# A change to a kernel

A Trainium2 kernel in raw Bass. Each change is traced through the code before it is run; then its result is given, and at the end why.

## The kernel

This version passes the check below. Parts that the changes do not touch are left out, as marked.

~~~python
from contextlib import ExitStack
import concourse.bass as bass
from concourse import mybir
P = 128
ALU = mybir.AluOpType
ACT = mybir.ActivationFunctionType
ET = mybir.EngineType
F32 = mybir.dt.float32
I32 = mybir.dt.int32
U16 = mybir.dt.uint16
EPS = 1e-5
ds = bass.ds
BATCH = 4
SLOTS = 64
GROUPS = SLOTS // BATCH
ONEHOTS = 8
EAS = 8
BEHIND = 4
SUMS = 3
XG = 13
BANKS = 4
WORDS = 8
MWORDS = 9
REC_U = 4
def gnn_kernel(nc, a, out):
    N, D = a["x"].shape
    E = a["src"].shape[0]
    T = -(-N // P)
    LAST = N - (T - 1) * P
    NP = T * P
    DH = D // P
    W = D + 1
    B = -(-E // P)
    KT = -(-B // P)
    KLAST = B - (KT - 1) * P
    NAT = KT * P
    PAIRS = -(-(B + T) // (2 * BATCH)) * (2 * BATCH)
    HALF = PAIRS // 2
    QB = PAIRS // BATCH
    GB = -(-B // BATCH)
    TT = T + 1
    PAD = T * P
    assert DH == 2 and HALF <= 512 and PAD > N and SLOTS >= T + 3 + 2 * BATCH
    assert WORDS == 2 * BATCH and SLOTS * W < 1 << 16 and B < 1 << 16 and SLOTS & (SLOTS - 1) == BANKS & (BANKS - 1) == 0
    sums = [nc.dram_tensor(f"sums_by_src{j}", (NP + P, D), F32).ap() for j in range(SUMS)]
    rec_u_dram = nc.dram_tensor("records_put_in_order", (KT * P * P, REC_U), I32).ap()
    table = {k: nc.dram_tensor(f"table_{k}", (NP, D), F32).ap() for k in ("g0", "g1", "g2", "x3")}
    table["x"] = a["x"]
    with ExitStack() as ctx:
        def sb(name, shape, dt=F32):
            return ctx.enter_context(nc.sbuf_tensor(name, shape, dt))
        sems = {}
        def sm(name):
            if name not in sems:
                sems[name] = ctx.enter_context(nc.semaphore(name))
            return sems[name]
        acc4 = ctx.enter_context(nc.psum_tensor("acc4", [P, BANKS * 512], F32))
        high = ctx.enter_context(nc.psum_tensor("high", [P, (8 - BANKS) * 512], F32))
        bank = [acc4[:, i * 512:(i + 1) * 512] for i in range(BANKS)] + [high[:, i * 512:(i + 1) * 512] for i in range(8 - BANKS)]
        X = sb("X", [P, T * D])
        H = sb("H", [P, T * D])
# ... lines 62 to 70 left out
        onehot = sb("onehot", [P, ONEHOTS, P])
        wt = {k: sb(f"wt_{k}", [P, DH, D]) for k in "abcd"}
        iota_row = sb("iota_row", [P, P])
        ident = sb("ident", [P, P])
        below, upto = X[:, T * D - 2 * P:T * D - P], X[:, T * D - P:T * D]
        ones = sb("ones", [P, P])
        bias = sb("bias", [P, 3, D])
        stats = sb("stats", [P, DH, T * 6])
# ... lines 79 to 97 left out
        EA = E1[:, 0:EAS * D].rearrange("p (s d) -> p s d", d=D)
# ... lines 99 to 102 left out
        def nat(i, dt=F32):
            part = H[:, i * NAT:(i + 1) * NAT]
            return part if dt == F32 else part.bitcast(dt)
        dstf, srcf, w_n = (nat(i) for i in range(3))
        src_i, dst_i, next_i = (nat(i, I32) for i in range(3, 6))
# ... lines 108 to 117 left out
        scr = {"dst": {"b": X[:, 0:PAIRS], "oh": X[:, PAIRS:2 * PAIRS], "t": X[:, 2 * PAIRS:3 * PAIRS], "sel": sel}}
        assert KT * PAIRS <= 7 * NAT and 13 * NAT + 512 <= T * D
        pre = [X[:, (3 + KT) * PAIRS + i * NAT:(3 + KT) * PAIRS + (i + 1) * NAT] for i in range(3)]
        assert (3 + KT) * PAIRS + 3 * NAT + 2 * P <= T * D
        stage_rec = ring[:, 0:16 * REC_U].bitcast(I32).rearrange("p (s w) -> p s w", w=REC_U)
        stage_rec_f = ring[:, 0:16 * REC_U].rearrange("p (s w) -> p s w", w=REC_U)
        stage_idx = ring[:, 16 * REC_U:16 * REC_U + 16].bitcast(I32)
        XR = ring[:, 0:T * D]
        wnat = ring[:, T * D:T * D + 4 * DH * D].rearrange("p (q h d) -> p q h d", q=4, h=DH)
        TMP0 = T * D + 4 * DH * D
        NTMP = (SLOTS * W - TMP0) // D
        assert NTMP >= 6
        def tmp(i):
            return ring[:, TMP0 + i * D:TMP0 + (i + 1) * D]
        aT0 = [tmp(0), tmp(1)]
        dg = [tmp(2)[:, 0:P], tmp(2)[:, P:2 * P]]
        c_bc = [tmp(3)[:, 0:P], tmp(3)[:, P:2 * P], tmp(4)[:, 0:P], tmp(4)[:, P:2 * P]]
        zero = tmp(6)
        assert NTMP >= 7
        diag, eqw, cT = (ring[:, i * 2 * BATCH * P:(i + 1) * 2 * BATCH * P].rearrange("p (s j) -> p s j", j=P) for i in range(3))
        rows_at = 3 * 2 * BATCH * P
        rows = ring[:, rows_at:rows_at + 4 * BATCH * D].rearrange("p (s d) -> p s d", d=D)
        GT = 4
        part = ring[:, 0:2 * SUMS * GT * D].rearrange("p (h j c) -> p h j c", j=SUMS, c=GT * D)
        assert 2 * SUMS * GT * D <= T * D
        assert rows_at + 4 * BATCH * D <= T * D
        def buf4(i):
            return [ring[:, (4 * i + j) * D:(4 * i + j + 1) * D] for j in range(4)]
        aT, gA, gB, hT, mT = (buf4(i) for i in range(5))
        Z = ring[:, 20 * D:20 * D + 8 * D]
        block = ctx.enter_context(nc.Block())
        def tile(buf, t):
            return buf[:, t * D:(t + 1) * D]
        def chunk(buf, h):
            return buf[:, h * P:(h + 1) * P]
        AGGS = [("dst", "x"), ("src", "y"), ("dst", "g0"), ("dst", "g1"), ("dst", "g2"), ("dst", "x3")]
        def landing(n, k):
            n -= n > 1
            size = lambda kk: min(BATCH, B - kk * BATCH)
            g = k % GROUPS
            each = sum(size(kk) for kk in range(g, GB, GROUPS))
            return sm(f"gathered{g}"), 16 * (n * each + sum(size(kk) for kk in range(g, k + 1, GROUPS)))
        def before_stage(n):
            return n - (n > 1)
        def written(name):
            return sm(f"written_{name}"), 16 * T
        @block.sync
        def _(sp):
            def load(dst, src, sem):
                sp.dma_start(dst, src).then_inc(sem, 16)
            def by_blocks(dst, src, skip, sem):
                v = dst.rearrange("p (j e) -> p j e", j=KT)
                full = (KT - 1) * P * P
                load(v[:, 0:KT - 1, :], src[skip:skip + full].rearrange("(j p e) -> p j e", p=P, e=P), sem)
                rows = (E - skip - full) // P
                at = skip + full + rows * P
                load(v[0:rows, KT - 1, :], src[skip + full:at].rearrange("(p e) -> p e", e=P), sem)
                load(v[rows:rows + 1, KT - 1, 0:E - at], src[at:E].rearrange("(p e) -> p e", p=1), sem)
            def columns(i, name):
                with nc.allow_non_contiguous_dma(reason="256 words"):
                    load(pcol[:, i, :], a[name].rearrange("(h p) -> p h", p=P), sm("cols_in"))
            def row(to, name, sem):
                load(to, a[name].rearrange("(o d) -> o d", o=1).to_broadcast((P, D)), sem)
            def weights(k, name):
                load(wt[k][:, :, :], a[name].rearrange("(h k) n -> k h n", k=P), sm("weights_in"))
            def free_slots(n, k):
                if 0 <= k < GB - GROUPS:
                    last_pair = sp.value_load(need[AGGS[n][0]][0:1, k:k + 1], min_val=1, max_val=PAIRS + 1)
                    sp.wait_ge(sm(f"summed{n}"), last_pair)
                    sp.sem_inc(sm("freed"), 1)
            def relay(n):
                for k in range(GB):
                    sp.wait_ge(*landing(n, k))
                    sp.sem_inc(sm(f"landed{n}"), min(BATCH, B - k * BATCH))
                    if k == BEHIND and n == 0:
                        sp.wait_ge(sm("tables_done"), n + 1)
                    free_slots(n, k - BEHIND)
            def store_table(name, src, ready, base=0):
                for t in range(T):
                    sp.wait_ge(ready, base + t + 1)
                    sp.dma_start(table[name][t * P:(t + 1) * P, :], src(t)).then_inc(sm(f"written_{name}"), 16)
            sp.wait_ge(sm("fills"), 1)
            by_blocks(dst_i, a["dst"], 0, sm("dst_in"))
            by_blocks(next_i, a["dst"], 1, sm("dst_in"))
            by_blocks(src_i, a["src"], 0, sm("src_in"))
            by_blocks(w_n, a["edge_weight"], 0, sm("src_in"))
            sp.wait_ge(sm("dst_in"), 96)
            sp.wait_ge(sm("src_in"), 96)
            sp.wait_ge(sm("disorder_known"), 1)
            disorder = sp.value_load(unsorted[0:1, 0:1], min_val=0, max_val=E)
            with sp.If(disorder > 0):
                sp.wait_ge(sm("put_in_order"), 1)
                with nc.allow_non_contiguous_dma(reason="a word of each record"):
                    for f, to in enumerate((dst_i, src_i, w_n.bitcast(I32))):
                        for j in range(KT):
                            sp.dma_start(to[:, j * P:(j + 1) * P],
                                         rec_u_dram[j * P * P:(j + 1) * P * P, f:f + 1].rearrange("(p e) w -> p (e w)", p=P))\
                              .then_inc(sm("taken_back"), 16)
                    sp.wait_ge(sm("idx_ready"), 1)
                    for b in range(0, B, 32):
                        n = min(32, B - b)
                        sp.dma_start(idx["dst"][:, b:b + n],
                                     rec_u_dram[b * P:(b + n) * P, 1:2].rearrange("(b e) w -> e (b w)", e=P))\
                          .then_inc(sm("taken_back"), 16)
                sp.wait_ge(sm("taken_back"), 16 * (KT * 3 + -(-B // 32)))
            sp.sem_inc(sm("edges_ready"), 1)
            for i, name in enumerate(("b1", "g1", "beta1", "br", "b2", "g2", "beta2")):
                columns(i, "L0_gnn_" + name)
            relay(0)
            sp.wait_ge(sm("summed0"), PAIRS + 1)
            sp.wait_ge(sm("xr_free"), 1)
            for q, name in enumerate(("L0_gnn_w1", "L0_gnn_wr", "L0_gnn_wroot", "L0_gnn_w2")):
                load(wnat[:, q, :, :], a[name].rearrange("(h o) k -> o h k", o=P), sm("wnat_in"))
            for t in range(T):
                n = min(P, N - t * P)
                load(tile(XR, t)[0:n, :], a["x"][t * P:t * P + n, :], sm(f"x_in{t // XG}"))
            sp.wait_ge(sm("conv_weights"), 1)
            weights("c", "L1_gnn_W")
            row(bias[:, 1, :], "L1_gnn_b", sm("b_in"))
            for j in range(SUMS):
                sp.dma_start(sums[j][0:NP, :].rearrange("(p t) d -> p t d", t=T),
                             zero.unsqueeze(1).to_broadcast((P, T, D))).then_inc(sm("sums_in0"), 16)
            sp.wait_ge(sm("y_product"), T)
            weights("a", "L2_gnn_W1")
            weights("b", "L2_gnn_W2")
            weights("c", "L2_gnn_W3")
            sp.wait_ge(sm("seed_rows"), T)
            sp.wait_ge(sm("z_shifted"), T)
            for i in range(3):
                row(bias[:, i, :], f"L2_gnn_b{i + 1}", sm("b_in"))
            for j in range(SUMS):
                sp.wait_ge(sm(f"added{j}"), 16 * len(range(j, B, SUMS)))
            for g in range(-(-T // GT)):
                t0, t1 = g * GT, min(T, (g + 1) * GT)
                if g >= 2:
                    sp.wait_ge(sm("sum_kept"), g - 1)
                for j in range(SUMS):
                    load(part[:, g % 2, j, 0:(t1 - t0) * D],
                         sums[j][0:NP, :].rearrange("(p t) d -> p (t d)", t=T)[:, t0 * D:t1 * D], sm(f"sums_in{g % 2}"))
            store_table("g0", lambda t: tile(H, t), sm("ln1_own"))
# ... lines 258 to 262 left out
            for q, name in enumerate(("L3_gnn_W1", "L3_gnn_W2")):
                load(wnat3[:, q, :, :], a[name].rearrange("(h o) k -> o h k", o=P), sm("weights_in"))
            for i, name in enumerate(("b1", "bn1_gamma", "bn1_beta", "bn1_mean", "bn1_var")):
                columns(i, "L3_gnn_" + name)
# ... lines 267 to 272 left out
            with sp.If(disorder == 0):
                for k in range(GB):
                    if k >= 2:
                        sp.wait_ge(sm("landed5"), (k - 1) * BATCH)
                    for b in range(k * BATCH, min(B, (k + 1) * BATCH)):
                        n = min(P, E - b * P)
                        sp.dma_start(EA[0:n, b % EAS, :], a["edge_attr_256"][b * P:b * P + n, :])\
                          .then_inc(sm(f"ea_in{k % 2}"), 16)
# ... lines 281 to 297 left out
            def link(ins, chain="pool_chain"):
                chains[chain] += 1
                ins.then_inc(sm(chain), 1)
                pool.wait_ge(sm(chain), chains[chain])
# ... lines 302 to 412 left out
        def _(pe):
            def turn(to, src):
                for h in range(DH):
                    last = pe.transpose(chunk(to, h), chunk(src, h), ident[:, :])
                return last
            def to_features(to, pairs, more=()):
                for o in range(DH):
                    steps = [(wk[:, k, o * P:(o + 1) * P], chunk(val, k)) for wk, val in pairs for k in range(DH)]
                    steps += [(chunk(row_, o), val) for row_, val in more]
                    for i, (wk, val) in enumerate(steps):
                        last = pe.matmul(chunk(to, o), wk, val, start=(i == 0), stop=(i == len(steps) - 1))
                return last
            def to_nodes(to, wk, val):
                for k in range(DH):
                    last = pe.matmul(to[:, 0:D], chunk(val, k), wk[:, k, :], start=(k == 0), stop=(k == DH - 1))
                return last
            def one(to, w_, v, start=True, stop=True):
                return pe.matmul(to, w_, v, start=start, stop=stop, skip_group_check=True)
            def tile_starts(k, which):
                c = cols[which]
                pe.wait_ge(sm("counted"), k + 1)
                one(bank[6][:, 0:TT], below[:, :], cnt_d[:, 0:TT], True, False)
                one(bank[6][:, 0:TT], ones[:, :], cnt[:, 0:TT], False, True)
                one(bank[7][0:TT, 0:1], cnt[:, 0:TT], ones[:, 0:1])
                one(bank[7][0:TT, 1:2], cnt[:, 1:TT + 1], ones[:, 0:1]).then_inc(sm("starts_mm"), 1)
            def tile_pairs(k, which):
                nb = cols[which][0:TT, 3:4]
                pe.wait_ge(sm("blocks_known"), k + 1)
                one(bank[7][0:TT, 0:1], below[0:TT, 0:TT], nb)
                one(bank[7][0:TT, 1:2], upto[0:TT, 0:TT], nb)
                one(bank[7][0:1, 2:2 + TT], nb, upto[0:TT, 0:TT]).then_inc(sm("pairs_mm"), 1)
            def pair_tables(k, which, vals):
# ... lines 445 to 460 left out
                for i in range(2):
                    last = one(bank[2][0:1, i * P:(i + 1) * P], need_cols[:, i:i + 1], ident[:, :])
                last.then_inc(sm("need_mm"), 1)
            def turn_edges(src, banks):
                for j in range(KT):
                    n = P if j < KT - 1 else KLAST
                    last = pe.transpose(bank[banks[j // 4]][:, j % 4 * P:j % 4 * P + n], src[0:n, j * P:(j + 1) * P],
                                        ident[0:n, 0:n])
                return last
            def arm(n):
                for i in range(BANKS):
                    for c in range(3):
                        last = one(bank[i][:, c * P:(c + 1) * P], ones[:, :], ident[:, :], start=(c == 0))
                last.then_inc(sm("armed"), 1)
                pe.sem_inc(sm(f"summed{n}"), 1)
            def sum_pairs(n, between=None):
                which, name = AGGS[n]
                width = W if n == 0 else D
                for q in range(QB):
                    if between is not None:
                        between(q)
                    _, words = nc.values_load_multi_w_load_instructions(
                        prow[which][0:1, WORDS * q:WORDS * (q + 1)], engines=[ET.PE], min_val=0, max_val=(SLOTS - 1) * W,
                        skip_runtime_bounds_check_because="made of clamped numbers")
                    pe.wait_ge(sm("onehot_ready"), before_stage(n) * QB + q + 1)
                    for j in range(BATCH):
                        slot = nc.s_assert_within(words[j], 0, (SLOTS - 1) * W,
                                                  skip_runtime_bounds_check_because="a block's number modulo the ring")
                        to = nc.s_assert_within(words[BATCH + j], 0, (BANKS - 1) * 512,
                                                skip_runtime_bounds_check_because="a tile's number modulo the banks")
                        pe.matmul(acc4[:, ds(to, width)], onehot[:, (q * BATCH + j) % ONEHOTS, :], ring[:, ds(slot, width)],
                                  start=False, stop=True, skip_group_check=True).then_inc(sm(f"summed{n}"), 1)
            pe.wait_ge(sm("constants"), 1)
            pe.wait_ge(sm("turnable"), 1)
            turn_edges(srcf, (4, 5)).then_inc(sm("idx_turned"), 1)
            pe.wait_ge(sm("constants"), 2)
            pe.wait_ge(sm("disorder_counted"), 1)
            one(bank[7][:, 0:1], ones[:, :], dcol[:, :]).then_inc(sm("disorder_mm"), 1)
            tile_starts(0, "dst")
            tile_pairs(0, "dst")
            pe.wait_ge(sm("idx_ready"), 1)
            pe.wait_ge(sm("turnable"), 2)
            pair_tables(0, "dst", [dstf, srcf, w_n])
            pe.wait_ge(sm("tables_done"), 1)
            arm(0)
            def rows_of_pairs(q):
                if q == 160:
                    pe.wait_ge(sm("rows_known"), 1)
                    turn_edges(first, (4, 5)).then_inc(sm("rows_mm"), 1)
            sum_pairs(0, rows_of_pairs)
            pe.wait_ge(sm("evicted0"), T)
            pe.wait_ge(sm("wnat_in"), 64)
            for q in range(4):
                for k in range(DH):
                    for o in range(DH):
                        last = pe.transpose(bank[4 + q][:, k * D + o * P:k * D + (o + 1) * P],
                                            wnat[:, q, o, k * P:(k + 1) * P], ident[:, :])
                last.then_inc(sm("w_turned"), 1)
            for i in range(T + 1):
                if i < T:
                    if i % XG == 0:
                        pe.wait_ge(sm(f"x_in{i // XG}"), 16 * min(XG, T - i))
                    if i >= 2:
                        pe.wait_ge(sm("y_xT"), i - 1)
                    turn(bank[i % 2], tile(XR, i)).then_inc(sm("y_turned"), 1)
                if i >= 1:
                    t = i - 1
                    pe.wait_ge(sm("w_copied"), 4)
                    pe.wait_ge(sm("y_xT"), t + 1)
                    if t >= 2:
                        pe.wait_ge(sm("y_stats"), t - 1)
                    to_features(bank[2 + t % 2], [(wt["a"], tile(H, t))]).then_inc(sm("y_mm"), 1)
            pe.wait_ge(sm("bn1"), 1)
            for h in range(DH):
                one(bank[6][:, 0:D], c_bc[h], wt["b"][:, h, :], h == 0, h == DH - 1)
            for o in range(DH):
                for h in range(DH):
                    last = one(bank[7][:, o:o + 1], wt["c"][:, h, o * P:(o + 1) * P], bn_s[:, 3, h:h + 1], h == 0, h == DH - 1)
            last.then_inc(sm("conv_mm"), 1)
            pe.wait_ge(sm("bn1"), 2)
            for i, w_ in enumerate("bc"):
                for k in range(DH):
                    for h in range(DH):
                        last = one(bank[4 + i][:, k * D:(k + 1) * D], wnat[:, 0, h, k * P:(k + 1) * P], wt[w_][:, h, :],
                                   h == 0, h == DH - 1)
            last.then_inc(sm("conv_mm"), 1)
            for i in range(T + 2):
                if i < T:
                    if i >= 2:
                        pe.wait_ge(sm("conv_aT"), i - 1)
                    turn(bank[i % 2], tile(X, i)).then_inc(sm("conv_turned"), 1)
                if 1 <= i <= T:
                    t = i - 1
                    pe.wait_ge(sm("conv_weights"), 1)
                    pe.wait_ge(sm("conv_aT"), t + 1)
                    pe.wait_ge(sm("conv_dg"), t + 1)
                    if t >= 2:
                        pe.wait_ge(sm("conv_gelu"), t - 1)
                    to_features(bank[2 + t % 2], [(wt["a"], aT0[t % 2]), (wt["b"], tile(H, t))],
                                [(bias[:, 0, :], dg[t % 2])]).then_inc(sm("conv_mid"), 1)
                if i >= 2:
                    t = i - 2
                    pe.wait_ge(sm("conv_gelu"), t + 1)
                    if t >= 2:
                        pe.wait_ge(sm("y_stats"), T + t - 1)
                    to_features(bank[4 + t % 2], [(wt["d"], tile(H, t))]).then_inc(sm("conv_u"), 1)
            pe.wait_ge(sm("bn2"), 1)
            for h in range(DH):
                one(bank[6][:, h * P:(h + 1) * P], c_bc[h], ident[:, :])
                last = one(bank[7][:, h * P:(h + 1) * P], c_bc[2 + h], ident[:, :])
            last.then_inc(sm("z_mm"), 1)
            pe.wait_ge(sm("z_weights"), 1)
            for t in range(T):
                if t >= 2:
                    pe.wait_ge(sm("z_v"), t - 1)
                to_nodes(bank[t % 2], wt["d"], tile(H, t)).then_inc(sm("z_product"), 1)
            pe.wait_ge(sm("weights_in"), 16)
            for i in range(T + 1):
                if i < T:
                    pe.wait_ge(sm("ln0_rows"), i + 1)
                    if i >= 2:
                        pe.wait_ge(sm("y1_xT"), i - 1)
                    turn(bank[2 + i % 2], tile(X, i)).then_inc(sm("y1_turned"), 1)
                if i >= 1:
                    t = i - 1
                    pe.wait_ge(sm("y1_xT"), t + 1)
                    if t >= 2:
                        pe.wait_ge(sm("y_rows"), t - 1)
                    to_nodes(bank[4 + t % 2], wt["c"], aT0[t % 2]).then_inc(sm("y_product"), 1)
            pe.wait_ge(sm("y_rows"), T)
            pe.sem_inc(sm("o_mm"), 1)
# ... lines 592 to 624 left out
            def gcn(l):
                base = l * T
                pe.wait_ge(sm("weights_in"), 16 * 4)
                for i in range(T + 1):
                    if i < T:
                        pe.wait_ge(sm(f"evicted{2 + l}"), i + 1)
                        if i >= 4:
                            pe.wait_ge(sm("gcn_aT"), base + i - 3)
                        turn(bank[4 + i % 4], tile(H, i)).then_inc(sm("gcn_turned"), 1)
                    if i >= 1:
                        t = i - 1
# ... lines 636 to 638 left out
                        if t >= 4:
                            pe.wait_ge(sm("gcn_taken"), base + t - 3)
                        to_nodes(bank[t % 4], wt["abc"[l]], aT[t % 4]).then_inc(sm("gcn_product"), 1)
                pe.wait_ge(sm("gcn_taken"), base + T)
            gcn(0)
# ... lines 644 to 667 left out
            for i in range(T + 2):
                if i < T:
                    pe.wait_ge(sm("evicted5"), i + 1)
                    if i >= 4:
                        pe.wait_ge(sm("ffn_hT"), i - 3)
                    turn(bank[4 + i % 4], tile(H, i)).then_inc(sm("ffn_turned"), 1)
                if 1 <= i <= T:
                    t = i - 1
# ... lines 676 to 679 left out
                    if t >= 2:
                        pe.wait_ge(sm("ffn_gelu"), t - 1)
                    to_features(bank[t % 2], [(wt["a"], hT[t % 4])]).then_inc(sm("ffn_mid"), 1)
                if i >= 2:
                    t = i - 2
                    pe.wait_ge(sm("ffn_gelu"), t + 1)
                    if t >= 2:
                        pe.wait_ge(sm("ffn_taken"), t - 1)
                    to_nodes(bank[2 + t % 2], wt["b"], mT[t % 4]).then_inc(sm("ffn_product"), 1)
        @block.scalar
        def _(act):
            sc = nc.scalar
            def root(out_, in_, n):
                act.wait_ge(sm("vars_known"), n)
                sc.activation(out_, in_, ACT.Sqrt).then_inc(sm("roots"), 1)
            def keep_idx(which, n):
                act.wait_ge(sm("idx_turned"), n)
                sc.copy(idx_ap[which][:, 0:512], bank[4][:, :])
                sc.copy(idx_ap[which][:, 512:B], bank[5][:, 0:B - 512]).then_inc(sm("idx_ready"), 1)
            def sum_tiles(n, into, seed):
                which, name = AGGS[n]
                width = W if n == 0 else D
                act.wait_ge(sm("armed"), before_stage(n) + 1)
                for t in range(BANKS):
                    seed(t, bank[t][:, 0:width]).then_inc(sm(f"cleared{n}"), 1)
                if into is H and n < 5:
                    act.wait_ge(*written(name))
                for t in range(T):
                    end = act.value_load(tile_end[which][0:1, t:t + 1], min_val=1, max_val=PAIRS + 1)
                    act.wait_ge(sm(f"cleared{n}"), t + 1)
                    act.wait_ge(sm(f"summed{n}"), end)
                    from_ = bank[t % BANKS]
                    last = sc.copy(tile(into, t), from_[:, 0:D])
                    if n == 0:
                        last = sc.copy(deg[:, t:t + 1], from_[:, D:W])
                    last.then_inc(sm(f"evicted{n}"), 1)
                    if t + BANKS < T:
                        act.wait_ge(sm(f"evicted{n}"), t + 1)
                        seed(t + BANKS, from_[:, 0:width]).then_inc(sm(f"cleared{n}"), 1)
                    elif t + BANKS == T:
                        act.wait_ge(sm(f"evicted{n}"), t + 1)
                        act.sem_inc(sm(f"cleared{n}"), 1)
            act.wait_ge(sm("src_in"), 96)
            sc.copy(srcf, src_i).then_inc(sm("turnable"), 1)
            keep_idx("dst", 1)
            act.wait_ge(sm("edges_ready"), 1)
            sc.copy(srcf, src_i).then_inc(sm("turnable"), 1)
            act.wait_ge(sm("tables_done"), 1)
            sum_tiles(0, X, lambda t, to: sc.activation(to, ones[:, 0:1].to_broadcast((P, W)), ACT.Copy, scale=0.0))
            for q in range(4):
                act.wait_ge(sm("w_turned"), q + 1)
                sc.copy(wt["abcd"[q]][:, :, :].rearrange("p h d -> p (h d)"), bank[4 + q]).then_inc(sm("w_copied"), 1)
            for t in range(T):
                act.wait_ge(sm("y_turned"), t + 1)
                sc.copy(tile(H, t), bank[t % 2][:, 0:D]).then_inc(sm("y_xT"), 1)
            root(bn_s[:, 1, :], bn_s[:, 0, :], 1)
            for i in range(T + 1):
                if i < T:
                    act.wait_ge(sm("conv_turned"), i + 1)
                    if i >= 2:
                        act.wait_ge(sm("conv_mid"), i - 1)
                    sc.copy(aT0[i % 2], bank[i % 2][:, 0:D]).then_inc(sm("conv_aT"), 1)
                if i >= 1:
                    t = i - 1
                    act.wait_ge(sm("conv_mid"), t + 1)
                    for h in range(DH):
                        last = sc.activation(chunk(tile(H, t), h), chunk(bank[2 + t % 2], h), ACT.Gelu, bias=bn_s[:, 4, h:h + 1])
                    last.then_inc(sm("conv_gelu"), 1)
            root(bn_s[:, 1, :], bn_s[:, 0, :], 2)
            root(std[:, :], rstd[:, :], 3)
            root(dis[:, :], deg[:, :], 4)
            for i in range(T + 1):
                if i < T:
                    act.wait_ge(sm("y1_turned"), i + 1)
                    if i >= 2:
                        act.wait_ge(sm("y_product"), i - 1)
                    sc.copy(aT0[i % 2], bank[2 + i % 2][:, 0:D]).then_inc(sm("y1_xT"), 1)
                if i >= 1:
                    t = i - 1
                    act.wait_ge(sm("y_product"), t + 1)
                    sc.copy(tile(H, t), bank[4 + t % 2][:, 0:D]).then_inc(sm("y_rows"), 1)
            def clear_rows(g):
                for h in range(2):
                    last = sc.activation(bank[4 + 2 * (g % 2) + h], ones[:, 0:1].to_broadcast((P, 2 * D)), ACT.Copy, scale=0.0)
                last.then_inc(sm("rows_out"), 1)
            act.wait_ge(sm("y_rows"), T)
            clear_rows(0)
            clear_rows(1)
            for g in range(GB):
                end = act.value_load(need["dst"][0:1, g:g + 1], min_val=1, max_val=PAIRS + 1)
                act.wait_ge(sm("o_mm"), end)
                if g >= 4:
                    for j in range(SUMS):
                        act.wait_ge(sm(f"added{j}"), 16 * len(range(j, (g - 3) * BATCH, SUMS)))
                s = g % 4 * BATCH
                for h in range(2):
                    last = sc.copy(rows[:, s + 2 * h:s + 2 * h + 2, :].rearrange("p s d -> p (s d)"), bank[4 + 2 * (g % 2) + h])
                last.then_inc(sm("rows_kept"), 1)
                act.wait_ge(sm("rows_kept"), g + 1)
                clear_rows(g)
            root(std[:, :], rstd[:, :], 5)
            act.wait_ge(sm("ln1_own"), T)
            sum_tiles(2, H, lambda t, to: sc.copy(to, tile(H, t)))
            def gcn(l):
                base = l * T
                lag = 2
                for i in range(T + lag):
                    if i < T:
                        act.wait_ge(sm("gcn_turned"), base + i + 1)
                        if i >= 4:
                            act.wait_ge(sm("gcn_product"), base + i - 3)
                        sc.copy(aT[i % 4], bank[4 + i % 4][:, 0:D]).then_inc(sm("gcn_aT"), 1)
                    if i >= lag and l < 2:
                        t = i - lag
                        act.wait_ge(sm("gcn_taken"), base + t + 1)
                        if t >= 4:
                            act.wait_ge(sm("gcn_rows"), base + t - 3)
                        sc.activation(gB[t % 4], gA[t % 4], ACT.Gelu_apprx_tanh).then_inc(sm("gcn_gelu"), 1)
            gcn(0)
            act.wait_ge(sm("gcn_rows"), T)
# ... lines 800 to 809 left out
            for i in range(T + 1):
                if i < T:
                    act.wait_ge(sm("ffn_turned"), i + 1)
                    if i >= 4:
                        act.wait_ge(sm("ffn_mid"), i - 3)
                    sc.copy(hT[i % 4], bank[4 + i % 4][:, 0:D]).then_inc(sm("ffn_hT"), 1)
                if i >= 1:
                    t = i - 1
# ... lines 818 to 825 left out
        def _(dve):
# ... lines 827 to 829 left out
            def link(ins):
                chain[0] += 1
                ins.then_inc(sm("vec_chain"), 1)
                dve.wait_ge(sm("vec_chain"), chain[0])
            def ask_root(n):
                dve.sem_inc(sm("vars_known"), 1)
                dve.wait_ge(sm("roots"), n)
            def count_below(keys, t):
                chain[0] += 1
                if t > 2:
                    dve.wait_ge(sm("vec_chain"), chain[0] - 2)
                ts((mask, scan)[t % 2], keys, float(t), 0.0, ALU.is_lt, ALU.add, accum_out=cnt[:, t:t + 1])\
                    .then_inc(sm("vec_chain"), 1)
            def count_ends(k):
                memset(cnt[:, 0:1], 0.0)
                link(memset(cnt[:, TT:TT + 1], float(NAT)))
                link(tt(cnt_d[:, 0:TT], cnt[:, 1:TT + 1], cnt[:, 0:TT], ALU.subtract))
                dve.sem_inc(sm("counted"), 1)
            def blocks_of_tiles(k, which):
                c = cols[which]
                dve.wait_ge(sm("starts_mm"), k + 1)
                copy(base[:, 0:TT], bank[6][:, 0:TT])
                ts(cols_i[0:TT, 0:1], bank[7][0:TT, 0:1], 0.0, None, ALU.add)
                link(ts(cols_i[0:TT, 1:2], bank[7][0:TT, 1:2], float(P - 1), None, ALU.add))
                link(ts(cols_i[0:TT, :], cols_i[0:TT, :], 7, None, ALU.logical_shift_right))
                link(copy(c[0:TT, 4:6], cols_i[0:TT, :]))
                link(tt(c[0:TT, 3:4], c[0:TT, 5:6], c[0:TT, 4:5], ALU.subtract))
                link(ts(c[0:TT, 3:4], c[0:TT, 3:4], 1.0, None, ALU.max))
                dve.sem_inc(sm("blocks_known"), 1)
            def pairs_of_tiles(k, which):
                c = cols[which]
                dve.wait_ge(sm("pairs_mm"), k + 1)
                link(copy(c[0:TT, 0:2], bank[7][0:TT, 0:2]))
                ts(tile_end[which][:, :], bank[7][0:1, 2:2 + TT], 1.0, None, ALU.add)
                link(tt(c[0:TT, 2:3], c[0:TT, 4:5], c[0:TT, 0:1], ALU.subtract))
            def mark_pairs(k, which):
                c, s = cols[which], scr[which]
                ts(bc[which][0:TT, 0:P], ones[0:TT, :], c[0:TT, 2:3], None, ALU.mult)
                ts(bc[which][0:TT, P:2 * P], ones[0:TT, :], kcol[0:TT, 0:1], None, ALU.mult)
                link(ts(s["oh"][0:TT, :], s["b"][0:TT, :], c[0:TT, 0:1], None, ALU.is_ge))
                link(stt(s["oh"][0:TT, :], s["b"][0:TT, :], c[0:TT, 1:2], s["oh"][0:TT, :], ALU.is_lt, ALU.mult))
                dve.sem_inc(sm("pairs_marked"), 1)
            def select_blocks(k, which):
                s = scr[which]
                dve.wait_ge(sm("tables_mm"), 2 * k + 1)
                for i in range(2):
                    half = slice(i * HALF, (i + 1) * HALF)
                    tt(s["b"][:, half], s["b"][:, half], bank[4 + i][:, 0:HALF], ALU.add)
                    last = copy(s["t"][:, half], bank[6 + i][:, 0:HALF])
                link(last)
                link(ts(s["b"], s["b"], float(B - 1), None, ALU.min))
                for j in range(KT):
                    last = ts(s["sel"][:, j, :], s["b"], kcol[:, j:j + 1], None, ALU.is_equal)
                last.then_inc(sm("selected"), 1)
            def pairs_needed(which):
                s = scr[which]
                link(ts(need_cols[:, 2:4], kcol[:, 0:2], float(BATCH), float(BATCH - 1), ALU.mult, ALU.add))
                for i in range(2):
                    link(ts(s["oh"], s["b"], need_cols[:, 2 + i:3 + i], 0.0, ALU.is_le, ALU.add,
                            accum_out=need_cols[:, i:i + 1]))
                dve.sem_inc(sm("need_counted"), 1)
# ... lines 891 to 913 left out
            def places(k, which):
                s = scr[which]
                dve.wait_ge(sm("tables_mm"), 2 * k + 2)
                for i in range(2):
                    half = slice(i * HALF, (i + 1) * HALF)
                    copy(src_q[:, half], bank[6 + i][:, 0:HALF])
                    copy(w_q[:, half], bank[i][:, 0:HALF])
                    last = stt(dl_ap[which][:, half], s["t"][:, half], -float(P), bank[4 + i][:, 0:HALF], ALU.mult, ALU.add)
                link(last)
                dve.wait_ge(sm("need_mm"), k + 1)
                link(ts(need[which][0:1, :], bank[2][0:1, 0:2 * P], 1.0, None, ALU.add))
                dve.sem_inc(sm("tables_done"), 1)
            def one_hots(n, q):
                which = AGGS[n][0]
                _, (block_end, tile_end_) = nc.values_load_multi_w_load_instructions(
                    lasts[which][0:1, 2 * q:2 * q + 2], engines=[ET.DVE], min_val=0, max_val=1023,
                    skip_runtime_bounds_check_because="made of clamped numbers")
                if q >= 2:
                    dve.wait_ge(sm(f"summed{n}"), (q - 1) * BATCH + 1)
                elif n > 2:
                    dve.wait_ge(sm(f"summed{n - 1}"), PAIRS + 1)
                elif n == 2:
                    dve.wait_ge(sm("c_mm"), QB)
                s = q * BATCH % ONEHOTS
                dve.wait_ge(sm(f"landed{n}"), block_end)
                dve.wait_ge(sm(f"cleared{n}"), tile_end_)
                last = tt(onehot[:, s:s + BATCH, :], iota_row[:, :].unsqueeze(1).to_broadcast((P, BATCH, P)),
                          dl_ap[which][:, q * BATCH:(q + 1) * BATCH].unsqueeze(2).to_broadcast((P, BATCH, P)), ALU.is_equal)
                last.then_inc(sm("onehot_ready"), 1)
            def messages(k):
                here = min(BATCH, B - k * BATCH)
                dve.wait_ge(*landing(5, k))
                dve.wait_ge(sm(f"ea_in{k % 2}"), 16 * sum(min(BATCH, B - kk * BATCH) for kk in range(k % 2, k + 1, 2)))
                g = ring_v[:, k * BATCH % SLOTS:k * BATCH % SLOTS + here, 0:D]
                at = k * BATCH % EAS
                link(tt(g, g, EA[:, at:at + here, :], ALU.add))
                ts(g, g, 0.0, None, ALU.max).then_inc(sm("landed5"), here)
            def layer_norm(n):
                st = ln_stats.rearrange("p (t c) -> p t c", c=6)
                tt(mean[:, :], st[:, :, 1], st[:, :, 4], ALU.add)
                tt(ln_w[:, 0, :], st[:, :, 1], st[:, :, 4], ALU.subtract)
                link(tt(ln_w[:, 1, :], st[:, :, 2], st[:, :, 5], ALU.add))
                ts(mean[:, :], mean[:, :], 0.5, None, ALU.mult)
                link(stt(ln_w[:, 2, :], ln_w[:, 0, :], 0.25, ln_w[:, 0, :], ALU.mult, ALU.mult))
                link(stt(rstd[:, :], ln_w[:, 1, :], 1.0 / D, ln_w[:, 2, :], ALU.mult, ALU.add))
                link(ts(rstd[:, :], rstd[:, :], EPS, None, ALU.add))
                ask_root(n)
                link(nc.vector.reciprocal(rstd[:, :], std[:, :]))
            def row_stats(t, v):
                return nc.vector.bn_stats(ln_stats[:, t * 6:(t + 1) * 6], v)
            def normal(t, v):
                return ts(tile(X, t), v, mean[:, t:t + 1], rstd[:, t:t + 1], ALU.subtract, ALU.mult)
            def batch_norm(n, lin, g, b):
                for h in range(DH):
                    last = nc.vector.bn_aggr(bn_mv[:, h, :], stats[:, h, :])
                link(last)
                fixed_norm(n, bn_mv[:, :, 0], bn_mv[:, :, 1], g, b, lin)
# ... lines 971 to 1014 left out
            def rows_of_edges(q):
                if q == 0:
                    dve.wait_ge(sm("turnable"), 2)
                    link(memset(first, 0.0))
                if 1 <= q < P:
                    link(tt(same3[:, :, 0:P - q], src3[:, :, q:P], src3[:, :, 0:P - q], ALU.is_equal))
                    link(tt(first3[:, :, q:P], first3[:, :, q:P], same3[:, :, 0:P - q], ALU.max))
                if q == P:
                    ts(same3, iota_row[:, :].unsqueeze(1).to_broadcast((P, KT, P)), float(NP), None, ALU.add)
                    copy(node_tile.bitcast(I32), srcf)
                    link(copy(node_lane.bitcast(I32), srcf))
                    tt(same, same, first, ALU.mult)
                    ts(node_tile.bitcast(I32), node_tile.bitcast(I32), 7, None, ALU.logical_shift_right)
                    link(ts(node_lane.bitcast(I32), node_lane.bitcast(I32), P - 1, None, ALU.bitwise_and))
                    ts(first, first, -1.0, 1.0, ALU.mult, ALU.add)
                    link(stt(node_lane, node_lane.bitcast(I32), float(T), node_tile.bitcast(I32), ALU.mult, ALU.add))
                    link(tt(node_lane, node_lane, first, ALU.mult))
                    link(tt(first, node_lane, same, ALU.add))
                    dve.sem_inc(sm("rows_known"), 1)
                if q == 166:
                    dve.wait_ge(sm("rows_mm"), 1)
                    copy(to_b[:, 0:512], bank[4])
                    copy(to_b[:, 512:B], bank[5][:, 0:B - 512]).then_inc(sm("rows_known"), 1)
            for q in range(QB):
                one_hots(0, q)
                rows_of_edges(q)
            dve.wait_ge(sm("summed0"), PAIRS + 1)
            memset(zero, 0.0)
            memset(tile(XR, T - 1), 0.0).then_inc(sm("xr_free"), 1)
            for t in range(T):
                dve.wait_ge(sm("y_mm"), t + 1)
                n = LAST if t == T - 1 else P
                for h in range(DH):
                    last = nc.vector.bn_stats(stats[:, h, t * 6:(t + 1) * 6], bank[2 + t % 2][:, h * P:h * P + n])
                last.then_inc(sm("y_stats"), 1)
            dve.wait_ge(sm("y_stats"), T)
            dve.wait_ge(sm("cols_in"), 16 * 7)
            batch_norm(1, pcol[:, 0, :], pcol[:, 1, :], pcol[:, 2, :])
            for h in range(DH):
                last = ts(c_bc[h], ones[:, :], bn_s[:, 3, h:h + 1], None, ALU.mult)
            link(last)
            dve.sem_inc(sm("bn1"), 1)
            dve.wait_ge(sm("conv_mm"), 1)
            link(copy(bias[:, 0, :], bank[6][:, 0:D]))
            link(tt(bn_s[:, 4, :], bank[7][:, 0:DH], pcol[:, 3, :], ALU.add))
            for w_ in "bc":
                for h in range(DH):
                    last = ts(wt[w_][:, h, :], wt[w_][:, h, :], bn_s[:, 2, h:h + 1], None, ALU.mult)
            link(last)
            dve.sem_inc(sm("bn1"), 1)
            dve.wait_ge(sm("conv_mm"), 2)
            for i, w_ in enumerate("ab"):
                last = copy(wt[w_][:, :, :].rearrange("p h d -> p (h d)"), bank[4 + i])
            link(last)
            dve.sem_inc(sm("conv_weights"), 1)
            dve.wait_ge(sm("evicted0"), T)
            for i in range(T + 2):
                if i < T:
                    if i >= 2:
                        dve.wait_ge(sm("conv_mid"), i - 1)
                    ts(dg[i % 2], ident[:, :], deg[:, i:i + 1], None, ALU.mult).then_inc(sm("conv_dg"), 1)
                if i >= 2:
                    t = i - 2
                    dve.wait_ge(sm("conv_u"), t + 1)
                    n = LAST if t == T - 1 else P
                    for h in range(DH):
                        last = nc.vector.bn_stats(stats[:, h, t * 6:(t + 1) * 6], bank[4 + t % 2][:, h * P:h * P + n])
                    last.then_inc(sm("y_stats"), 1)
            dve.wait_ge(sm("y_stats"), T + T)
            batch_norm(2, pcol[:, 4, :], pcol[:, 5, :], pcol[:, 6, :])
            for h in range(DH):
# ... lines 1086 to 1089 left out
            dve.wait_ge(sm("z_mm"), 1)
            copy(bias[:, 2, :], bank[7][:, 0:D])
            for h in range(DH):
                last = tt(wt["d"][:, h, :], wt["d"][:, h, :], bank[6][:, 0:D], ALU.mult)
            link(last)
            dve.sem_inc(sm("z_weights"), 1)
            for i in range(T + 2):
                if i < T:
                    dve.wait_ge(sm("z_product"), i + 1)
                    stt(tile(X, i), tile(XR, i), 2.0, bank[i % 2][:, 0:D], ALU.mult, ALU.add).then_inc(sm("z_v"), 1)
                if 1 <= i <= T:
                    t = i - 1
                    dve.wait_ge(sm("z_v"), t + 1)
                    tt(tile(X, t), tile(X, t), bias[:, 2, :], ALU.add).then_inc(sm("z_shifted"), 1)
                if i >= 2:
                    t = i - 2
# ... lines 1106 to 1115 left out
            for t in range(T):
                dve.wait_ge(sm("y1_turned"), t + 1)
                tt(tile(X, t), tile(X, t), bias[:, 1, :], ALU.add).then_inc(sm("seed_rows"), 1)
            for i in range(QB + 2):
                if i < QB:
# ... lines 1121 to 1146 left out
            for g in range(-(-T // GT)):
                t0, t1 = g * GT, min(T, (g + 1) * GT)
                dve.wait_ge(sm(f"sums_in{g % 2}"), 16 * SUMS * (g // 2 + 1) + (16 * SUMS if g % 2 == 0 else 0))
                p0, p1, p2 = (part[:, g % 2, j, 0:(t1 - t0) * D] for j in range(SUMS))
                link(tt(p0, p0, p1, ALU.add))
# ... lines 1152 to 1246 left out
            for i in range(T + 2):
# ... lines 1248 to 1251 left out
                if 1 <= i <= T:
                    t = i - 1
                    dve.wait_ge(sm("ffn_taken"), t + 1)
                    tt(tile(H, t), tile(H, t), bias[:, 2, :], ALU.add).then_inc(sm("ffn_v"), 1)
                if i >= 2:
                    t = i - 2
# ... lines 1258 to 1263 left out
_INS = ["x", "src", "dst", "edge_attr_256", "edge_weight",
# ... lines 1265 to 1270 left out
def kernel(**inputs):
# ... lines 1272 to 1277 left out
    for name in _INS:
        arr = _np.ascontiguousarray(inputs[name])
        arrays[f"in_{name}_dram"] = arr
        args[name] = nc.dram_tensor(f"in_{name}_dram", arr.shape, _mybir.dt.from_np(arr.dtype), kind="ExternalInput").ap()
    n, d = inputs["x"].shape
    out = nc.dram_tensor("out_0_dram", (n, d), _mybir.dt.float32, kind="ExternalOutput").ap()
# ... lines 1284 to 1287 left out
~~~

## The check

Each version is built for the chip and then run in the instruction-level simulator with its race detector on. The run must end, and the outputs must be finite and agree with the reference within bounds. A version can fail by a data race, a semaphore race, a deadlock, NaN or inf, wrong values, a read of memory that it has not written, or a refusal by the build. The simulator fills memory that was never written with NaN and refuses most reads of bytes that still belong to an earlier tile. The race detector takes semaphore waits and drains, with what follows from them, as order. Queue order serves between TensorE's matmuls and transposes, except in the row-tile case below; on another engine it does not order a compute instruction's write after an earlier compute instruction's read, whatever the distance. It also counts as data races, when nothing orders them, two engines on one PSUM bank and 32-partition quadrant, reads included; two matmuls from different row tiles of one tiling mode into one bank and quadrant; and two Pool instructions in which different Q7 cores both read or both write the same 16 partitions, the cores being counted from each operand's start partition. A wait on an engine's compute instruction covers its earlier compute instructions. Most reads of SBUF or PSUM bytes last written under another tensor's name are refused, padding included.

## Change 1, to the kernel above

~~~diff
--- before.py
+++ after.py
@@ -16,8 +16,10 @@
 ONEHOTS = 8
 EAS = 8
 BEHIND = 4
+Y0 = 40
+YS = 2
 SUMS = 3
-XG = 13
+XG = 17
 BANKS = 4
 WORDS = 8
 MWORDS = 9
@@ -145,6 +147,12 @@
             return [ring[:, (4 * i + j) * D:(4 * i + j + 1) * D] for j in range(4)]
         aT, gA, gB, hT, mT = (buf4(i) for i in range(5))
         Z = ring[:, 20 * D:20 * D + 8 * D]
+        y_rows_in = [bias[:, i, :] for i in range(3)]
+        y_turned_in = [wt["c"][:, i, :] for i in range(DH)]
+        def y_step(q, lag):
+            t, r = divmod(q - Y0 - lag, YS)
+            return t if r == 0 and 0 <= t < T else None
+        assert Y0 + YS * T + 4 < 160
         block = ctx.enter_context(nc.Block())
         def tile(buf, t):
             return buf[:, t * D:(t + 1) * D]
@@ -192,6 +200,12 @@
                     if k == BEHIND and n == 0:
                         sp.wait_ge(sm("tables_done"), n + 1)
                     free_slots(n, k - BEHIND)
+                    t = y_step(k, -2) if n == 0 else None
+                    if t is not None:
+                        if t >= 3:
+                            sp.wait_ge(sm("y_turned"), t - 2)
+                        rows_ = min(P, N - t * P)
+                        load(y_rows_in[t % 3][0:rows_, :], a["x"][t * P:t * P + rows_, :], sm(f"x_in{t % 3}"))
             def store_table(name, src, ready, base=0):
                 for t in range(T):
                     sp.wait_ge(ready, base + t + 1)
@@ -223,6 +237,7 @@
             sp.sem_inc(sm("edges_ready"), 1)
             for i, name in enumerate(("b1", "g1", "beta1", "br", "b2", "g2", "beta2")):
                 columns(i, "L0_gnn_" + name)
+            load(wt["d"][:, :, :], a["L0_gnn_w1"].rearrange("(h o) k -> o h k", o=P), sm("wnat_in"))
             relay(0)
             sp.wait_ge(sm("summed0"), PAIRS + 1)
             sp.wait_ge(sm("xr_free"), 1)
@@ -507,29 +522,40 @@
                 if q == 160:
                     pe.wait_ge(sm("rows_known"), 1)
                     turn_edges(first, (4, 5)).then_inc(sm("rows_mm"), 1)
-            sum_pairs(0, rows_of_pairs)
+            def between(q):
+                rows_of_pairs(q)
+                if q == Y0 - 4:
+                    pe.wait_ge(sm("wnat_in"), 16)
+                    for k in range(DH):
+                        for o in range(DH):
+                            last = pe.transpose(bank[4][:, k * D + o * P:k * D + (o + 1) * P],
+                                                wt["d"][:, o, k * P:(k + 1) * P], ident[:, :])
+                    last.then_inc(sm("w_turned"), 1)
+                t = y_step(q, 0)
+                if t is not None:
+                    pe.wait_ge(sm(f"x_in{t % 3}"), 16 * (t // 3 + 1))
+                    if t < 2:
+                        pe.wait_ge(sm("w_copied"), 1)
+                    else:
+                        pe.wait_ge(sm("y_xT"), t - 1)
+                    turn(bank[4 + t % 2], y_rows_in[t % 3]).then_inc(sm("y_turned"), 1)
+                t = y_step(q, 1)
+                if t is not None:
+                    pe.wait_ge(sm("w_copied"), 1)
+                    pe.wait_ge(sm("y_xT"), t + 1)
+                    if t >= 2:
+                        pe.wait_ge(sm("y_stats"), t - 1)
+                    to_features(bank[6 + t % 2], [(wt["a"], y_turned_in[t % 2])]).then_inc(sm("y_mm"), 1)
+            sum_pairs(0, between)
             pe.wait_ge(sm("evicted0"), T)
-            pe.wait_ge(sm("wnat_in"), 64)
+            pe.wait_ge(sm("wnat_in"), 80)
             for q in range(4):
                 for k in range(DH):
                     for o in range(DH):
                         last = pe.transpose(bank[4 + q][:, k * D + o * P:k * D + (o + 1) * P],
                                             wnat[:, q, o, k * P:(k + 1) * P], ident[:, :])
                 last.then_inc(sm("w_turned"), 1)
-            for i in range(T + 1):
-                if i < T:
-                    if i % XG == 0:
-                        pe.wait_ge(sm(f"x_in{i // XG}"), 16 * min(XG, T - i))
-                    if i >= 2:
-                        pe.wait_ge(sm("y_xT"), i - 1)
-                    turn(bank[i % 2], tile(XR, i)).then_inc(sm("y_turned"), 1)
-                if i >= 1:
-                    t = i - 1
-                    pe.wait_ge(sm("w_copied"), 4)
-                    pe.wait_ge(sm("y_xT"), t + 1)
-                    if t >= 2:
-                        pe.wait_ge(sm("y_stats"), t - 1)
-                    to_features(bank[2 + t % 2], [(wt["a"], tile(H, t))]).then_inc(sm("y_mm"), 1)
+            pe.wait_ge(sm("w_copied"), 5)
             pe.wait_ge(sm("bn1"), 1)
             for h in range(DH):
                 one(bank[6][:, 0:D], c_bc[h], wt["b"][:, h, :], h == 0, h == DH - 1)
@@ -548,11 +574,16 @@
                 if i < T:
                     if i >= 2:
                         pe.wait_ge(sm("conv_aT"), i - 1)
+                        pe.wait_ge(sm("conv_xT"), i - 1)
+                    if i % XG == 0:
+                        pe.wait_ge(sm(f"x_in{i // XG}"), 16 * len(range(i // XG, T, 3)) + 16 * min(XG, T - i))
                     turn(bank[i % 2], tile(X, i)).then_inc(sm("conv_turned"), 1)
+                    turn(bank[i % 2][:, D:2 * D], tile(XR, i)).then_inc(sm("conv_turned"), 1)
                 if 1 <= i <= T:
                     t = i - 1
                     pe.wait_ge(sm("conv_weights"), 1)
                     pe.wait_ge(sm("conv_aT"), t + 1)
+                    pe.wait_ge(sm("conv_xT"), t + 1)
                     pe.wait_ge(sm("conv_dg"), t + 1)
                     if t >= 2:
                         pe.wait_ge(sm("conv_gelu"), t - 1)
@@ -727,18 +758,16 @@
             act.wait_ge(sm("tables_done"), 1)
             sum_tiles(0, X, lambda t, to: sc.activation(to, ones[:, 0:1].to_broadcast((P, W)), ACT.Copy, scale=0.0))
             for q in range(4):
-                act.wait_ge(sm("w_turned"), q + 1)
+                act.wait_ge(sm("w_turned"), q + 2)
                 sc.copy(wt["abcd"[q]][:, :, :].rearrange("p h d -> p (h d)"), bank[4 + q]).then_inc(sm("w_copied"), 1)
-            for t in range(T):
-                act.wait_ge(sm("y_turned"), t + 1)
-                sc.copy(tile(H, t), bank[t % 2][:, 0:D]).then_inc(sm("y_xT"), 1)
             root(bn_s[:, 1, :], bn_s[:, 0, :], 1)
             for i in range(T + 1):
                 if i < T:
-                    act.wait_ge(sm("conv_turned"), i + 1)
+                    act.wait_ge(sm("conv_turned"), 2 * i + 2)
                     if i >= 2:
                         act.wait_ge(sm("conv_mid"), i - 1)
                     sc.copy(aT0[i % 2], bank[i % 2][:, 0:D]).then_inc(sm("conv_aT"), 1)
+                    sc.copy(tile(H, i), bank[i % 2][:, D:2 * D]).then_inc(sm("conv_xT"), 1)
                 if i >= 1:
                     t = i - 1
                     act.wait_ge(sm("conv_mid"), t + 1)
@@ -1035,18 +1064,30 @@
                     dve.wait_ge(sm("rows_mm"), 1)
                     copy(to_b[:, 0:512], bank[4])
                     copy(to_b[:, 512:B], bank[5][:, 0:B - 512]).then_inc(sm("rows_known"), 1)
+            def first_pass(q):
+                if q == Y0 - 3:
+                    dve.wait_ge(sm("w_turned"), 1)
+                    copy(wt["a"][:, :, :].rearrange("p h d -> p (h d)"), bank[4]).then_inc(sm("w_copied"), 1)
+                t = y_step(q, 0)
+                if t is not None:
+                    dve.wait_ge(sm("y_turned"), t + 1)
+                    if t >= 2:
+                        dve.wait_ge(sm("y_mm"), t - 1)
+                    copy(y_turned_in[t % 2], bank[4 + t % 2][:, 0:D]).then_inc(sm("y_xT"), 1)
+                t = y_step(q, 3)
+                if t is not None:
+                    dve.wait_ge(sm("y_mm"), t + 1)
+                    n = LAST if t == T - 1 else P
+                    for h in range(DH):
+                        last = nc.vector.bn_stats(stats[:, h, t * 6:(t + 1) * 6], bank[6 + t % 2][:, h * P:h * P + n])
+                    last.then_inc(sm("y_stats"), 1)
             for q in range(QB):
                 one_hots(0, q)
                 rows_of_edges(q)
+                first_pass(q)
             dve.wait_ge(sm("summed0"), PAIRS + 1)
             memset(zero, 0.0)
             memset(tile(XR, T - 1), 0.0).then_inc(sm("xr_free"), 1)
-            for t in range(T):
-                dve.wait_ge(sm("y_mm"), t + 1)
-                n = LAST if t == T - 1 else P
-                for h in range(DH):
-                    last = nc.vector.bn_stats(stats[:, h, t * 6:(t + 1) * 6], bank[2 + t % 2][:, h * P:h * P + n])
-                last.then_inc(sm("y_stats"), 1)
             dve.wait_ge(sm("y_stats"), T)
             dve.wait_ge(sm("cols_in"), 16 * 7)
             batch_norm(1, pcol[:, 0, :], pcol[:, 1, :], pcol[:, 2, :])
~~~

### Trace

1. Hunks in order.
 - Constants `Y0 = 40`, `YS = 2`; `XG` goes from 13 to 17.
 - New views: `y_rows_in` on `bias`, `y_turned_in` on `wt["c"]`; `y_step`; an assert `Y0 + YS * T + 4 < 160`.
 - SP `relay(0)`: loads of x tiles into `y_rows_in` on `x_in0..2`, after `free_slots`, with a wait on `y_turned`.
 - SP: w1 into `wt["d"]` on `wnat_in`.
 - PE: `between(q)` with w1 transposes in bank 4, x transposes in banks 4/5, products in banks 6/7; the later y loop goes; `wnat_in` becomes 80.
 - PE conv: second transpose into columns D:2D, waits on `conv_xT` and `x_in`.
 - ACT: `w_turned` shifted by one; y copies go; conv also copies into `tile(H, i)`.
 - DVE: `first_pass(q)`; the later stats loop goes.

2. Sizes from the asserts and loops. D = 256. `copy(to_b[:, 512:B], ...)` needs B > 512, so KT >= 5. `13 * NAT + 512 <= T * D` with KT = 5 gives 8320 + 512 <= 256T, so T >= 35. `rows_of_edges` must reach q = 166, so QB >= 167 and PAIRS >= 668; PAIRS rounds B + T up to a multiple of 8, so B + T >= 665. A consistent set is T = 40, B = 625: PAIRS = 672, QB = 168, GB = 157. The exact shapes are not printed; step 7 tries other permitted values.

3. Weights. SP loads `wt["d"]`, PE at q = 36 waits `wnat_in` 16 and transposes into bank 4, DVE at q = 37 waits `w_turned` 1, copies to `wt["a"]` and raises `w_copied` to 1. Did the table phase still use bank 4? `places` reads banks 4 to 7, ends in a linked wait and then raises `tables_done`, on which PE waits before `arm(0)`. Later `wnat_in` 16 + 64 = 80, `w_turned` reaches 5 and ACT waits 2 to 5; `w_copied` reaches 5. These counts close.

4. PE against DVE. t = 0: PE at q = 40 turns into bank 4, DVE at q = 40 copies and sets `y_xT` 1, PE at q = 41 multiplies into bank 6, DVE at q = 43 takes stats. t = 2: PE at q = 44 waits `y_xT` 1 and at q = 45 `y_stats` 1. DVE rewrites `y_turned_in[0]` after `y_mm` 1. At every q DVE emits `one_hots(0, q)` before `first_pass(q)`, and PE reaches `between(q)` after only q batches, so neither of these two blocks the other. ACT uses banks 0 to 3 here; banks 4 to 7 pass between PE and DVE by the named waits. At q = 160 PE reuses banks 4/5; T = 40 ended them by q = 119, with `y_xT` T awaited.

5. Row buffers. Tile t goes to `bias[:, t % 3, :]`; from t = 3 SP waits `y_turned` t - 2, which covers the transpose of t - 3, itself after the full `x_in` count. So only one load per semaphore is in flight. The short last tile leaves older x rows in the rest; stats read only `h * P + n` columns. The later `x_in` wait adds `16 * len(range(i // XG, T, 3))`, the earlier loads; with T <= 51 that fits three semaphores. No fault in these counts.

6. SP against PE: can the load that PE awaits be issued? In `relay`, at batch k the order is `landing`, `sem_inc(landed0)`, `free_slots(n, k - BEHIND)`, then the load. Tile t is loaded at k = 38 + 2t, so first SP must pass `sp.wait_ge(sm("summed0"), last_pair)` for batch 34 + 2t, whose last block is 139 + 8t. PE waits for that load at q = 40 + 2t before any pair of batch q, with 160 + 8t pairs done and `summed0` at most 161 + 8t (`arm` gives the 1).
 `pairs_needed` counts the pairs with block <= 4k + 3, and `need` adds 1. A block that straddles a tile boundary has a pair in each tile, so the count to block b is about b + 1 plus the tile's number. The value wanted is therefore 141 + 8t plus the tile number of block 139 + 8t. SP can pass only while that number is at most 20.
 First trip, t = 0: block 139, tile 139 / 15.6 = 8; wanted 149, PE can give 161. Passes. Middle, t = 20: block 299, tile 19; wanted 320, available 321. It passes by one. Next region, t = 24: block 331, tile 21; wanted 354, available 353. SP waits on a pair of batch q = 88, and PE sits in `between(88)` at `pe.wait_ge(sm("x_in0"), 16 * 9)` for the ninth load on it, t = 24. Is `free_slots` skipped? Its condition is k < GB - GROUPS = 141, and k = 82, so it runs.
 Could something else raise `x_in0`? The group loads come after `relay(0)` on the same SP stream. Could something else raise `summed0`? Only PE's `arm` and matmuls. The cycle has no way out.

7. Dependence on shapes and data. With T = 40 the last trip is block 451, tile 28: wanted 481, available 473, eight short. T = 35, B = 640 gives t = 34, block 411, tile 22: also stuck. T = 41, B = 768 gives t = 40, block 459, tile 24: stuck. The lead of six batches, 24 pairs, is consumed by the extra pair per tile whenever destinations are spread roughly evenly. Sorting by dst does not alter this, as the blocks are in dst order by then. A strongly skewed dst could spare it.

8. Remaining places. Conv's second transpose fills bank columns 256 to 511, inside 2 KiB; PE waits `conv_aT` and `conv_xT` before reuse, and ACT waits `conv_turned` 2i + 2, both transposes. `tile(H, i)` is read by PE after `conv_xT` t + 1 and overwritten by gelu after `conv_mid`. Lines of `pair_tables`, `put_in_order` and `gather` are partly left out and carry no weight here. The Trainium skill's hang page names an unsatisfiable set of semaphore waits as a usual cause of a kernel hang; step 6 is one.

9. Weighing: no race or wrong count appeared in the printed lines. The circular wait between SP's `free_slots` and PE's `x_in` wait does not depend on timing, and it is met in the first aggregation. The forecast is a hang around tile 24 of the interleaved pass.

Verdict before the run: it deadlocks (chance of passing: 8 in 100).

### Result

The version deadlocked.

~~~text
DeadlockException: Deadlock detected!
simulate(): machine quiescent with 8 timeline(s) still parked — deadlock:
  Core 0: SP waits for PE, PE waits for SP.
  The program has branches, so an instruction said to be still to come may never run.
  Core 0: SP is stuck at I-1299 (EventSemaphore, just before kernel.py:175): summed0 (Sem117) is 361 and must be >= 362. PE I-40109 (Matmult, kernel.py:506) would add 1, but comes 5 instructions after I-40080, where PE is stuck; 471 more instructions would add to it.
  Core 0: PE is stuck at I-40080 (EventSemaphore, just before kernel.py:431): x_in1 (Sem131) is 128 and must be >= 144. SP I-1301 (DMACopy, kernel.py:175) would add 16, but comes 1 instruction after I-1299, where SP is stuck; 24 more instructions would add to it.
  Core 0: PL is stuck at I-14858 (RegisterMove, just before kernel.py:387): freed (Sem118) is 84 and must be >= 85. SP I-1299 (EventSemaphore, just before kernel.py:175) would add 1, but SP is stuck at it; 635 more instructions would add to it.
  Core 0: DVE is stuck at I-119399 (EventSemaphore, just before kernel.py:1076): y_turned (Sem133) is 25 and must be >= 26. PE I-40082 (Matmult, kernel.py:431) would add 1, but comes 2 instructions after I-40080, where PE is stuck; 23 more instructions would add to it.
  Core 0: ACT is stuck at I-109519 (TensorCopy, kernel.py:743): summed0 (Sem117) is 361 and must be >= 373. PE I-40109 (Matmult, kernel.py:506)
~~~

## Trying a fix

Step 6 found it: SP waits at `summed0` 361 of 362 in `free_slots(n, 84)`, before tile 25's load at k = 88; PE waits at q = 90 for that load, `x_in1` 128 of 144. The load must sit earlier in `relay`, yet late enough for its `y_turned` wait.

~~~diff
--- before.py
+++ after.py
@@ -201,5 +201,5 @@
                         sp.wait_ge(sm("tables_done"), n + 1)
                     free_slots(n, k - BEHIND)
-                    t = y_step(k, -2) if n == 0 else None
+                    t = y_step(k, -6) if n == 0 else None
                     if t is not None:
                         if t >= 3:
~~~

Tile t loads at k = 34 + 2t, so SP needs 125 + 8t plus the tile number, against PE's 161 + 8t: safe to number 36. The message's counts imply T = 49, where the last load meets about 31. Its `y_turned` wait needs pairs up to 136 + 8t, and 140 + 8t blocks are landed by then. Risk: skewed destinations, or a fault in the conv part that the deadlock hid; a pass is likely. Chance of passing: 84 in 100.

The patched version passed the check.

The run confirms that the earlier load breaks the deadlock and shows no second fault; the patched version was not run on a chip. It cures the fault for the drawn inputs. Destinations that put a late load's block beyond tile 36 could still deadlock. SP now waits for `y_turned` four batches earlier. More buffers in `y_rows_in` would relax that wait.

## Why change 1 failed

The rule is the code's own semaphore counts: a load that PE waits for between batches may stand only behind waits that the pairs already issued can satisfy. Each tile boundary adds a pair, so the distance must cover the tile number. Before the change the x loads followed `relay(0)` and PE awaited them after `sum_pairs(0)`, so no such cycle could form.

The cycle does not depend on timing, so a chip would hang too (not run); the Trainium skill's page on hangs lists unsatisfiable semaphore waits as a usual cause.

The trace in hindsight. The forecast was right, and step 6 decided it. One figure in step 7 is false: its lead of "six batches, 24 pairs" counts batch numbers, but before batch 40 + 2t PE has finished only 160 + 8t pairs against the 140 + 8t blocks wanted. The lead is five batches, 20 pairs, as step 6's limit of 20 says; the verdict does not rest on it. Steps 2, 4, 6 and 7 used assumed shapes, and T = 40, B = 625 put the stop at t = 24, q = 88. The counts printed by the run give T = 49 and PAIRS = 360 + 1 + 471 = 832, and it stopped one tile later; step 9's "around tile 24" allows that. The result settles step 7's doubt whether the destinations are skewed enough to spare it: they are not. The clean findings on steps 3, 5 and 8 lie partly beyond that stop; the patched version ran through those lines and passed, which bears them out as far as the check reaches.

To carry over. When a load is placed in a relay stream behind a wait on the consumer's progress, and the consumer waits for that load mid-loop, compare the count demanded with the count offered at late trips too, including increments that grow with the data, such as one extra pair per tile.
